# Spacing the first two tiles' table gathers on the GpSimd queue with fills of an extra SBUF buffer

A Trainium2 kernel in raw Bass, reviewed for correctness before it was run.

## The reference

~~~python
import numpy as np
import jax
import jax.numpy as jnp
def _softmax(x, axis=-1):
    return jax.nn.softmax(x, axis=axis)
def _gelu(x):
    return jax.nn.gelu(x, approximate=True)
def _silu(x):
    return jax.nn.silu(x)
def _sigmoid(x):
    return jax.nn.sigmoid(x)
def _layernorm(x, axis=-1, eps=1e-05):
    m = jnp.mean(x, axis=axis, keepdims=True)
    v = jnp.var(x, axis=axis, keepdims=True)
    return (x - m) / jnp.sqrt(v + eps)
def _scatter_add(tgt, idx, src, axis=0):
    return tgt.at[idx].add(src)
def _segment_sum(src, seg, n):
    return jax.ops.segment_sum(src, seg, n)
kernel_name = 'mk_dlrm_tower_d1_rec_r8_7f3dee'
def setup_inputs(seed: int=0):
    np.random.seed(seed)
    _w = jnp.asarray
    def _rec_inputs():
        import jax
        import jax.numpy as jnp
        _tk = jax.random.key(seed)
        ids = jnp.stack([jax.random.randint(jax.random.fold_in(_tk, 200 + f), (2048,), 0, v, jnp.int32) for f, v in enumerate([125000, 1000, 12500, 1000, 1000, 1250, 12500, 1250, 12500, 1000, 12500, 1000, 1250, 1250, 12500, 1250, 1250, 1000, 1000, 1250, 1250, 12500, 12500, 1250, 1250, 12500])], axis=1)
        tbl_0 = 0.05 * jax.random.normal(jax.random.fold_in(_tk, 500 + 0), (125000, 128), jnp.float32)
        tbl_1 = 0.05 * jax.random.normal(jax.random.fold_in(_tk, 500 + 1), (1000, 128), jnp.float32)
        tbl_2 = 0.05 * jax.random.normal(jax.random.fold_in(_tk, 500 + 2), (12500, 128), jnp.float32)
        tbl_3 = 0.05 * jax.random.normal(jax.random.fold_in(_tk, 500 + 3), (1000, 128), jnp.float32)
        tbl_4 = 0.05 * jax.random.normal(jax.random.fold_in(_tk, 500 + 4), (1000, 128), jnp.float32)
        tbl_5 = 0.05 * jax.random.normal(jax.random.fold_in(_tk, 500 + 5), (1250, 128), jnp.float32)
        tbl_6 = 0.05 * jax.random.normal(jax.random.fold_in(_tk, 500 + 6), (12500, 128), jnp.float32)
        tbl_7 = 0.05 * jax.random.normal(jax.random.fold_in(_tk, 500 + 7), (1250, 128), jnp.float32)
        tbl_8 = 0.05 * jax.random.normal(jax.random.fold_in(_tk, 500 + 8), (12500, 128), jnp.float32)
        tbl_9 = 0.05 * jax.random.normal(jax.random.fold_in(_tk, 500 + 9), (1000, 128), jnp.float32)
        tbl_10 = 0.05 * jax.random.normal(jax.random.fold_in(_tk, 500 + 10), (12500, 128), jnp.float32)
        tbl_11 = 0.05 * jax.random.normal(jax.random.fold_in(_tk, 500 + 11), (1000, 128), jnp.float32)
        tbl_12 = 0.05 * jax.random.normal(jax.random.fold_in(_tk, 500 + 12), (1250, 128), jnp.float32)
        tbl_13 = 0.05 * jax.random.normal(jax.random.fold_in(_tk, 500 + 13), (1250, 128), jnp.float32)
        tbl_14 = 0.05 * jax.random.normal(jax.random.fold_in(_tk, 500 + 14), (12500, 128), jnp.float32)
        tbl_15 = 0.05 * jax.random.normal(jax.random.fold_in(_tk, 500 + 15), (1250, 128), jnp.float32)
        tbl_16 = 0.05 * jax.random.normal(jax.random.fold_in(_tk, 500 + 16), (1250, 128), jnp.float32)
        tbl_17 = 0.05 * jax.random.normal(jax.random.fold_in(_tk, 500 + 17), (1000, 128), jnp.float32)
        tbl_18 = 0.05 * jax.random.normal(jax.random.fold_in(_tk, 500 + 18), (1000, 128), jnp.float32)
        tbl_19 = 0.05 * jax.random.normal(jax.random.fold_in(_tk, 500 + 19), (1250, 128), jnp.float32)
        tbl_20 = 0.05 * jax.random.normal(jax.random.fold_in(_tk, 500 + 20), (1250, 128), jnp.float32)
        tbl_21 = 0.05 * jax.random.normal(jax.random.fold_in(_tk, 500 + 21), (12500, 128), jnp.float32)
        tbl_22 = 0.05 * jax.random.normal(jax.random.fold_in(_tk, 500 + 22), (12500, 128), jnp.float32)
        tbl_23 = 0.05 * jax.random.normal(jax.random.fold_in(_tk, 500 + 23), (1250, 128), jnp.float32)
        tbl_24 = 0.05 * jax.random.normal(jax.random.fold_in(_tk, 500 + 24), (1250, 128), jnp.float32)
        tbl_25 = 0.05 * jax.random.normal(jax.random.fold_in(_tk, 500 + 25), (12500, 128), jnp.float32)
        _rk = jax.random.fold_in(_tk, 7)
        r_dense_features = -0.000292821 + 1.00034 * jax.random.normal(jax.random.fold_in(_rk, 101), (2048, 128), jnp.float32)
        W_top1 = 0.0405887 * jax.random.normal(jax.random.fold_in(_tk, 801), (607, 512), jnp.float32)
        W_top2 = 0.0441942 * jax.random.normal(jax.random.fold_in(_tk, 802), (512, 256), jnp.float32)
        W_top3 = 0.0625 * jax.random.normal(jax.random.fold_in(_tk, 803), (256, 1), jnp.float32)
        b_top1 = jnp.zeros((512,), jnp.float32)
        b_top2 = jnp.zeros((256,), jnp.float32)
        return (r_dense_features, ids, tbl_0, tbl_1, tbl_2, tbl_3, tbl_4, tbl_5, tbl_6, tbl_7, tbl_8, tbl_9, tbl_10, tbl_11, tbl_12, tbl_13, tbl_14, tbl_15, tbl_16, tbl_17, tbl_18, tbl_19, tbl_20, tbl_21, tbl_22, tbl_23, tbl_24, tbl_25, W_top1, b_top1, W_top2, b_top2, W_top3)
    r_dense_features, ids, tbl_0, tbl_1, tbl_2, tbl_3, tbl_4, tbl_5, tbl_6, tbl_7, tbl_8, tbl_9, tbl_10, tbl_11, tbl_12, tbl_13, tbl_14, tbl_15, tbl_16, tbl_17, tbl_18, tbl_19, tbl_20, tbl_21, tbl_22, tbl_23, tbl_24, tbl_25, W_top1, b_top1, W_top2, b_top2, W_top3 = _rec_inputs()
    def _L0_rec_setup():
        import jax, jax.numpy as jnp
        import numpy as np
        F = 26
        _TRIU_I, _TRIU_J = np.triu_indices(F + 1, k=1)
        key = jax.random.key(seed)
        k1, k2 = jax.random.split(key)
        B, D = (4096, 128)
        dense_features = jax.random.normal(k1, (B, D), dtype=jnp.float32)
        sparse_features = jax.random.normal(k2, (B, F, D), dtype=jnp.float32)
        return {'dense_features': dense_features, 'sparse_features': sparse_features}
    _L0_rec_all = _L0_rec_setup()
    _L0_rec_in = {k: v for k, v in _L0_rec_all.items() if k in ()}
    del _L0_rec_all
    return {'r_dense_features': r_dense_features, 'ids': ids, 'tbl_0': tbl_0, 'tbl_1': tbl_1, 'tbl_2': tbl_2, 'tbl_3': tbl_3, 'tbl_4': tbl_4, 'tbl_5': tbl_5, 'tbl_6': tbl_6, 'tbl_7': tbl_7, 'tbl_8': tbl_8, 'tbl_9': tbl_9, 'tbl_10': tbl_10, 'tbl_11': tbl_11, 'tbl_12': tbl_12, 'tbl_13': tbl_13, 'tbl_14': tbl_14, 'tbl_15': tbl_15, 'tbl_16': tbl_16, 'tbl_17': tbl_17, 'tbl_18': tbl_18, 'tbl_19': tbl_19, 'tbl_20': tbl_20, 'tbl_21': tbl_21, 'tbl_22': tbl_22, 'tbl_23': tbl_23, 'tbl_24': tbl_24, 'tbl_25': tbl_25, 'W_top1': W_top1, 'b_top1': b_top1, 'W_top2': W_top2, 'b_top2': b_top2, 'W_top3': W_top3}
def reference(r_dense_features, ids, tbl_0, tbl_1, tbl_2, tbl_3, tbl_4, tbl_5, tbl_6, tbl_7, tbl_8, tbl_9, tbl_10, tbl_11, tbl_12, tbl_13, tbl_14, tbl_15, tbl_16, tbl_17, tbl_18, tbl_19, tbl_20, tbl_21, tbl_22, tbl_23, tbl_24, tbl_25, W_top1, b_top1, W_top2, b_top2, W_top3):
    import jax
    import jax.numpy as jnp
    def _L0_rec_ref(dense_features, sparse_features):
        import jax, jax.numpy as jnp
        import numpy as np
        F = 26
        _TRIU_I, _TRIU_J = np.triu_indices(F + 1, k=1)
        combined = jnp.concatenate([dense_features[:, None, :], sparse_features], axis=1)
        interactions = jnp.einsum('bfd,bgd->bfg', combined, combined)
        interactions_flat = interactions[:, _TRIU_I, _TRIU_J]
        return jnp.concatenate([dense_features, interactions_flat], axis=1)
    e = jnp.stack([tbl_0[ids[:, 0]], tbl_1[ids[:, 1]], tbl_2[ids[:, 2]], tbl_3[ids[:, 3]], tbl_4[ids[:, 4]], tbl_5[ids[:, 5]], tbl_6[ids[:, 6]], tbl_7[ids[:, 7]], tbl_8[ids[:, 8]], tbl_9[ids[:, 9]], tbl_10[ids[:, 10]], tbl_11[ids[:, 11]], tbl_12[ids[:, 12]], tbl_13[ids[:, 13]], tbl_14[ids[:, 14]], tbl_15[ids[:, 15]], tbl_16[ids[:, 16]], tbl_17[ids[:, 17]], tbl_18[ids[:, 18]], tbl_19[ids[:, 19]], tbl_20[ids[:, 20]], tbl_21[ids[:, 21]], tbl_22[ids[:, 22]], tbl_23[ids[:, 23]], tbl_24[ids[:, 24]], tbl_25[ids[:, 25]]], axis=1)
    z = _L0_rec_ref(r_dense_features, e)
    z = z.reshape(z.shape[0], -1)
    h = jnp.concatenate([z, r_dense_features], axis=1)
    h = jnp.maximum(h @ W_top1 + b_top1, 0.0)
    h = jnp.maximum(h @ W_top2 + b_top2, 0.0)
    y = h @ W_top3
    return y
_drawn_inputs = setup_inputs
def setup_inputs(seed=0):
    import zlib
    import numpy as np
    out = dict(_drawn_inputs(seed))
    spreads = {'b_top1': (0.0, 0.1), 'b_top2': (0.0, 0.1)}
    factors = {}
    for name, (base, spread) in spreads.items():
        noise = np.random.default_rng([zlib.crc32(name.encode()), seed]).standard_normal(out[name].shape)
        drawn = base * np.exp(spread * noise) if base else spread * noise
        out[name] = jnp.asarray(drawn.astype(out[name].dtype))
    for name, factor in factors.items():
        out[name] = (out[name] * factor).astype(out[name].dtype)
    return out
~~~

## The kernel before

This version passed the check below.

~~~python
import concourse.bass as bass
from concourse import mybir
from contextlib import ExitStack
P = 128
TABLES = 26
F = TABLES + 1
HALF = F // 2
QUAD = 32
QUADS = P // QUAD
GROUP = 4
LOOKED_UP = 10
GATHERED = TABLES - LOOKED_UP
GROUPS = -(-GATHERED // GROUP)
LOOK_GROUPS = -(-LOOKED_UP // 2)
COLS = 4
DENSE_PAIRS = 4
COL_LOADS = -(-LOOKED_UP // COLS)
LOOK_FIRST = 3
SLOTS = 3
EARLY = 3
PACE_LEAD = 0.7
PIECES = 8
FLIP_BANKS = 3
MARK_CHUNKS = 28
FEAT_PITCH = 28
F_PER_CHUNK = 9
CHUNKS = F // F_PER_CHUNK
CHUNK = F_PER_CHUNK * HALF
G_EXT = F + HALF
BANK = 512
def pair_index(i, j):
    return i * F - i * (i + 1) // 2 + (j - i - 1)
def feature_order(table_rows):
    by_size = sorted(range(TABLES), key=lambda t: table_rows[t])
    small = by_size[:LOOKED_UP]
    return [t for t in range(TABLES) if t not in small] + small
def row_chunk(rows):
    return max(r for r in range(1, P + 1) if rows % r == 0)
def tower(nc, dense_columns, ids_by_sample, ids_in_pairs, row_numbers, tables, small_rows, eye, w1_pairs, w1, b1,
          w2, b2, w3, out):
    fp32, fp32r, i32 = mybir.dt.float32, mybir.dt.float32r, mybir.dt.int32
    ALU = mybir.AluOpType
    ACT = mybir.ActivationFunctionType
    batch, H1, H2 = dense_columns.shape[1], w1.shape[1], w2.shape[1]
    tiles = batch // P
    pairs = tiles // 2
    H1C, H2C = H1 // P, H2 // P
    PAIRS = F * (F - 1) // 2
    order = feature_order([t.shape[0] for t in tables])
    small = [tables[t] for t in order[GATHERED:]]
    R = [row_chunk(t.shape[0]) for t in small]
    N_CHUNKS = [t.shape[0] // r for t, r in zip(small, R)]
    MAX_CHUNKS = max(N_CHUNKS)
    FIRST_CHUNK = [sum(N_CHUNKS[:s]) for s in range(LOOKED_UP)]
    HALVES = 2 * LOOKED_UP
    SIZES = [n // 2 for n in N_CHUNKS for _ in range(2)]
    MARKS_AT = []
    for size in SIZES:
        at = MARKS_AT[-1] + SIZES[len(MARKS_AT) - 1] if MARKS_AT else 0
        MARKS_AT.append(at if at + size <= MARK_CHUNKS else 0)
    def marks_meet(g, h):
        a, b = MARKS_AT[g], MARKS_AT[h]
        return a < b + SIZES[h] and b < a + SIZES[g]
    MARKS_BACK = [min(back for back in range(1, HALVES + 1) if marks_meet((h - back) % HALVES, h))
                  for h in range(HALVES)]
    AHEAD = max(h for h in range(1, HALVES + 1) if sum(SIZES[:h]) <= MARK_CHUNKS)
    assert H1C == GROUPS == 4 and H2C == 2 and PIECES == 2 * GROUPS
    ctx = ExitStack()
    with ctx:
        def sb(name, shape, dt=fp32):
            return ctx.enter_context(nc.sbuf_tensor(name, shape, dt))
        def pb(name, shape):
            return ctx.enter_context(nc.psum_tensor(name, shape, fp32))
        def sem(name):
            return ctx.enter_context(nc.semaphore(name))
        idx = sb("idx", [P, tiles, TABLES], i32)
        dense_sb = sb("dense_sb", [P, DENSE_PAIRS, 2 * P])
        emb = sb("emb", [P, SLOTS, GATHERED * P])
        hi = [sb(f"hi_{s}", [P, N_CHUNKS[s], P], fp32r) for s in range(LOOKED_UP)]
        lo = [sb(f"lo_{s}", [P, N_CHUNKS[s], P], fp32r) for s in range(LOOKED_UP)]
        row_no = sb("row_no", [P, LOOKED_UP, MAX_CHUNKS])
        id_cols = sb("id_cols", [P, LOOKED_UP, 2 * P], mybir.dt.int16)
        marks = sb("marks", [P, MARK_CHUNKS, 2 * P], fp32r)
        ident = sb("ident", [P, P])
        feats = sb("feats", [P, 2, P, FEAT_PITCH])
        dots = sb("dots", [P, G_EXT * QUAD])
        pair_dots = sb("pair_dots", [P, F, HALF])
        xT = sb("xT", [P, CHUNKS, 2, P])
        w1p_sb = sb("w1p_sb", [P, CHUNKS, H1])
        w1d_sb = sb("w1d_sb", [P, H1])
        w2_sb = sb("w2_sb", [P, H1C, H2])
        w3_sb = sb("w3_sb", [P, H2C])
        b1_sb = sb("b1_sb", [P, H1C])
        b2_sb = sb("b2_sb", [P, H2C])
        hT = sb("hT", [P, H1C + H2C, 2 * P])
        y_sb = sb("y_sb", [1, 2 * P])
        h1T, h2T = hT[:, 0:H1C, :], hT[:, H1C:H1C + H2C, :]
        IN_FEATS = 5
        whole = feats[:, :, :, :].rearrange("d u p f -> d (u p f)")
        places = [whole[:, MAX_CHUNKS * P * s:MAX_CHUNKS * P * (s + 1)].rearrange("p (c d) -> p c d", d=P)
                  for s in range(IN_FEATS)]
        places += [dots[:, :].rearrange("p (c d) -> p c d", d=P),
                   w2_sb[:, :, :].rearrange("p c (u d) -> p (c u) d", d=P),
                   hT[:, :, :].rearrange("p c (u d) -> p (c u) d", d=P),
                   w1p_sb[:, :, :].rearrange("p c (u d) -> p (c u) d", d=P)]
        PLACES = len(places)
        w1b_sb = xT[:, :, :, :].rearrange("p c u s -> p (c u s)")[:, 0:H1]
        def place(s):
            return s if s < PLACES else (IN_FEATS, PLACES - 2, PLACES - 1)[s - PLACES]
        def waiting(s):
            return places[place(s)][:, 0:N_CHUNKS[s], :]
        flip_ps = pb("flip_ps", [P, FLIP_BANKS, GROUP, P])
        gram_ps = pb("gram_ps", [P, QUAD, QUAD])
        pairs_ps = pb("pairs_ps", [P, CHUNKS, P])
        mlp_ps = pb("mlp_ps", [P, 2, BANK])
        s_idx = [sem("first_idx_loaded"), sem("idx_loaded")]
        s_ident = sem("ident_loaded")
        s_weights = sem("weights_loaded")
        s_w1_parts = sem("w1_dense_parts_loaded")
        s_raw = [sem(f"raw_table_loaded_{v}") for v in range(PLACES)]
        s_rows = sem("row_numbers_loaded")
        s_cols = [sem(f"id_columns_loaded_{g}") for g in range(COL_LOADS)]
        s_emb = [[sem(f"gathered_{v}_{k}") for k in range(GROUPS)] for v in range(SLOTS)]
        s_dense = [sem(f"dense_loaded_{b}") for b in range(2)]
        s_dense_kept = sem("pairs_dense_kept")
        s_zeroed = sem("gram_psum_zeroed")
        s_hi = sem("tables_hi")
        s_lo = sem("tables_lo")
        s_marked = sem("half_tables_marked")
        s_looked = sem("half_tables_looked_up")
        s_flip = sem("groups_flipped")
        s_kept = [sem("even_tiles_groups_kept"), sem("odd_tiles_groups_kept")]
        s_found = sem("looked_up_groups_kept")
        s_gram = sem("gram_pieces")
        s_blocks = sem("dots_transposed")
        s_unroll = sem("tiles_unrolled")
        s_pairs = sem("tiles_paired")
        s_xT = sem("tiles_in_xT")
        s_w1d = sem("w1_dense_summed")
        s_mm = sem("mlp_products")
        s_act = sem("mlp_activations")
        s_out = sem("out_stored")
        block = ctx.enter_context(nc.Block())
        def features_in(k):
            return range(1 + GROUP * k, 1 + min(GROUP * (k + 1), GATHERED))
        def columns_in(g):
            return slice(COLS * g, min(COLS * (g + 1), LOOKED_UP))
        def looked_in(k):
            return range(2 * k, min(2 * k + 2, LOOKED_UP))
        turns = []
        for i in range(pairs):
            early = LOOK_FIRST
            turns += [("look", i, k) for k in range(early)]
            turns += [("flip", 2 * i, k) for k in range(GROUPS)] if i < EARLY else []
            turns += [("look", i, k) for k in range(early, LOOK_GROUPS)]
            turns += [("flip", 2 * i + 1, k) for k in range(GROUPS)]
            turns += [("flip", 2 * i + 2, k) for k in range(GROUPS)] if EARLY <= i + 1 < pairs else []
        turn_of = {what: m for m, what in enumerate(turns)}
        def turn_look(i, k):
            return turn_of["look", i, k]
        def turn_flip(t, k):
            return turn_of["flip", t, k]
        emptied_by = {turn_look(i, k): (s_found, LOOK_GROUPS * i + k + 1)
                      for i in range(pairs) for k in range(LOOK_GROUPS)}
        emptied_by |= {turn_flip(t, k): (s_kept[t % 2], GROUPS * (t // 2) + k + 1)
                       for t in range(tiles) for k in range(GROUPS)}
        STEPS = H1C + H2C + 1
        def places_of(i):
            def looks(h):
                return s_looked, HALVES * i + h + 1, 1.15
            def part_of_layers(q):
                return [(s_mm, STEPS * (i - 1) + q + 1, 1.9)] if i else []
            def piece(t, part):
                return s_gram, PIECES * t + part + 1, 0.4
            def flips(t, k):
                return [(s_flip, GROUPS * t + k + 1, 0.7)] if t % 2 or EARLY <= t // 2 < pairs else []
            even, odd, following = 2 * i, 2 * i + 1, 2 * i + 2
            places = [looks(h) for h in range(HALVES)] + part_of_layers(0)
            for k in range(GROUPS):
                places += [piece(even, 2 * k)] + flips(odd, k) + [piece(even, 2 * k + 1)] + part_of_layers(k + 1)
            places += [piece(odd, 0)] + flips(following, 0) + [piece(odd, 1)] + flips(following, 1)
            places += [piece(odd, 2), piece(odd, 3)] + part_of_layers(H1C + 1) + [piece(odd, 4)]
            places += flips(following, 2) + [piece(odd, 5)] + flips(following, 3) + [piece(odd, 6)]
            return places + part_of_layers(H1C + H2C) + [piece(odd, 7)]
        reached = []
        for i in range(pairs):
            spent, whole_pair = 0, sum(place[2] for place in places_of(i))
            for signal, value, length in places_of(i):
                spent += length
                reached.append((i + spent / whole_pair, signal, value))
        def pace(t, n):
            due = (GATHERED * t + n) / (2 * GATHERED) - PACE_LEAD
            behind = [place[1:] for place in reached if place[0] <= due]
            return behind[-1] if behind else None
        @block.sync
        def _(sp):
            def load_columns(i, of, g=0):
                sp.dma_start(id_cols[:, of, :], ids_in_pairs[i:i + 1, of, :].broadcast_to(
                    [P, of.stop - of.start, 2 * P])).then_inc(s_cols[g], 16)
            def load_table(s):
                sp.dma_start(waiting(s), small_rows[:, FIRST_CHUNK[s]:FIRST_CHUNK[s] + N_CHUNKS[s], :]
                             ).then_inc(s_raw[place(s)], 16)
            def load_dense(i, n):
                sp.dma_start(dense_sb[:, i % DENSE_PAIRS:i % DENSE_PAIRS + n, :],
                             dense_columns[:, 2 * P * i:2 * P * (i + n)].rearrange("d (i n) -> d i n", i=n)
                             ).then_inc(s_dense[i // 2 % 2], 16)
            def store(i):
                sp.wait_ge(s_act, STEPS * (i + 1))
                sp.dma_start(out[2 * P * i:2 * P * (i + 1), :].rearrange("p o -> o p"),
                             y_sb[:, :]).then_inc(s_out, 16)
            sp.dma_start(idx[:, 0, :], ids_by_sample[:, 0, :]).then_inc(s_idx[0], 16)
            load_columns(0, columns_in(0))
            load_table(0)
            sp.dma_start(row_no[:, :, :], row_numbers).then_inc(s_rows, 16)
            load_table(1)
            sp.dma_start(idx[:, 1:tiles, :], ids_by_sample[:, 1:tiles, :]).then_inc(s_idx[1], 16)
            sp.dma_start(ident[:, :], eye).then_inc(s_ident, 16)
            for s in range(2, LOOKED_UP):
                if s % COLS == 0:
                    load_columns(0, columns_in(s // COLS), s // COLS)
                if s == PLACES:
                    load_dense(0, 2)
                    load_dense(2, 2)
                    sp.dma_start(w1d_sb[:, :], w1[0:P, :]).then_inc(s_w1_parts, 16)
                    sp.dma_start(w1b_sb, w1[P + PAIRS:2 * P + PAIRS, :]).then_inc(s_w1_parts, 16)
                if s >= PLACES:
                    sp.wait_ge(s_lo, place(s) + 1)
                load_table(s)
            sp.dma_start(w3_sb[:, :], w3).then_inc(s_weights, 16)
            sp.dma_start(b1_sb[:, :], b1).then_inc(s_weights, 16)
            sp.dma_start(b2_sb[:, :], b2).then_inc(s_weights, 16)
            sp.wait_ge(s_lo, LOOKED_UP)
            sp.dma_start(w2_sb[:, :, :], w2.rearrange("(c p) n -> p c n", p=P)).then_inc(s_weights, 16)
            sp.dma_start(w1p_sb[0:CHUNK, :, :], w1_pairs).then_inc(s_weights, 16)
            for i in range(1, pairs):
                sp.wait_ge(s_marked, HALVES * i)
                load_columns(i, slice(0, LOOKED_UP))
                if i >= 2:
                    store(i - 2)
                if DENSE_PAIRS <= i + 1 < pairs and i % 2:
                    sp.wait_ge(s_mm, STEPS * (i + 2 - DENSE_PAIRS) + H1C)
                    load_dense(i + 1, 2)
            store(pairs - 2)
            store(pairs - 1)
            sp.wait_ge(s_out, 16 * pairs)
        @block.gpsimd
        def _(pool):
            for t in range(tiles):
                v = t % SLOTS
                if t < 2:
                    pool.wait_ge(s_idx[t], 16)
                for k in range(GROUPS):
                    if t >= SLOTS:
                        pool.wait_ge(s_flip, GROUPS * (t - SLOTS) + k + 1)
                    for f in features_in(k):
                        if pace(t, f - 1):
                            pool.wait_ge(*pace(t, f - 1))
                        nc.gpsimd.indirect_dma_start(
                            emb[:, v, (f - 1) * P:f * P], None, tables[order[f - 1]][:, :],
                            bass.IndirectOffsetOnAxis(ap=idx[:, t, order[f - 1]:order[f - 1] + 1], axis=0),
                        ).then_inc(s_emb[v][k], 16)
        @block.tensor
        def _(pe):
            def await_bank(m):
                if m >= FLIP_BANKS:
                    pe.wait_ge(*emptied_by[m - FLIP_BANKS])
            def flip(t, k):
                v, m = t % SLOTS, turn_flip(t, k)
                await_bank(m)
                pe.wait_ge(s_emb[v][k], 16 * len(features_in(k)) * (t // SLOTS + 1))
                for f in features_in(k):
                    last = nc.tensor.transpose(flip_ps[:, m % FLIP_BANKS, (f - 1) % GROUP, :], emb[:, v, (f - 1) * P:f * P],
                                               ident[:, :])
                last.then_inc(s_flip, 1)
            def look_up(i, k):
                m = turn_look(i, k)
                await_bank(m)
                for s in looked_in(k):
                    half = N_CHUNKS[s] // 2
                    if i == 0:
                        pe.wait_ge(s_lo, s + 1)
                    for x in range(2):
                        h = 2 * s + x
                        pe.wait_ge(s_marked, HALVES * i + h + 1)
                        for c in range(half):
                            for part in (hi, lo):
                                last = nc.tensor.matmul(
                                    flip_ps[:, m % FLIP_BANKS, 2 * (s % 2):2 * (s % 2) + 2, :],
                                    part[s][0:R[s], half * x + c, :],
                                    marks[0:R[s], MARKS_AT[h] + c, :],
                                    start=(x == 0 and c == 0 and part is hi),
                                    stop=(x == 1 and c == half - 1 and part is lo))
                        last.then_inc(s_looked, 1)
            def gram(t, part):
                u = t % 2
                if part == 0:
                    pe.wait_ge(s_kept[u], GROUPS * (t // 2 + 1))
                    pe.wait_ge(s_found, LOOK_GROUPS * (t // 2 + 1))
                    pe.wait_ge(s_dense_kept, t // 2 + 1)
                    if t:
                        pe.wait_ge(s_blocks, 2 * t)
                for n in range(QUAD // PIECES * part, QUAD // PIECES * (part + 1)):
                    for j in range(QUADS):
                        row = feats[:, u, QUAD * j + n, 0:F]
                        last = nc.tensor.matmul(gram_ps[QUAD * j:QUAD * j + F, n, 0:F], row, row,
                                                start=True, stop=True)
                last.then_inc(s_gram, 1)
            def pair_rows(t):
                pe.wait_ge(s_unroll, t + 1)
                if t:
                    pe.wait_ge(s_xT, t)
                rows = pair_dots[:, :, :].rearrange("p f k -> p (f k)")
                for c in range(CHUNKS):
                    last = nc.tensor.transpose(pairs_ps[0:CHUNK, c, :], rows[:, CHUNK * c:CHUNK * (c + 1)],
                                               ident[:, :])
                last.then_inc(s_pairs, 1)
            def layer(i, q):
                bank = mlp_ps[:, q % 2, 0:2 * P]
                if q == 0:
                    pe.wait_ge(s_xT, 2 * i + 2)
                if q != 1 and (i or q):
                    pe.wait_ge(s_act, STEPS * i + max(q - 1, 0))
                if q < H1C:
                    for c in range(CHUNKS):
                        nc.tensor.matmul(bank, w1p_sb[0:CHUNK, c, q * P:(q + 1) * P],
                                         xT[0:CHUNK, c, :, :], start=(c == 0), stop=False)
                    last = nc.tensor.matmul(bank, w1d_sb[:, q * P:(q + 1) * P],
                                            dense_sb[:, i % DENSE_PAIRS, :], start=False, stop=True)
                else:
                    for c in range(H1C):
                        if q == H1C:
                            pe.wait_ge(s_act, STEPS * i + c + 1)
                        last = nc.tensor.matmul(bank, w2_sb[:, c, (q - H1C) * P:(q - H1C + 1) * P],
                                                h1T[:, c, :], start=(c == 0), stop=(c == H1C - 1))
                last.then_inc(s_mm, 1)
            def third_layer(i):
                for c in range(H2C):
                    pe.wait_ge(s_act, STEPS * i + H1C + c + 1)
                    last = nc.tensor.matmul(mlp_ps[0:1, 0, 0:2 * P], w3_sb[:, c:c + 1], h2T[:, c, :],
                                            start=(c == 0), stop=(c == H2C - 1))
                last.then_inc(s_mm, 1)
            def looking_up(i, groups=range(LOOK_GROUPS)):
                for k in groups:
                    look_up(i, k)
                    if i and k == 1:
                        pair_rows(2 * i - 1)
            def grams(t, part):
                gram(t, part)
                flip(t + 1, part // 2)
                gram(t, part + 1)
            def even_gram(i):
                layer(i - 1, 0)
                for k in range(GROUPS):
                    gram(2 * i, 2 * k)
                    flip(2 * i + 1, k)
                    gram(2 * i, 2 * k + 1)
                    if k + 1 < H1C:
                        layer(i - 1, k + 1)
            def odd_gram(i):
                def next_flip(k):
                    if i + 1 >= EARLY:
                        flip(2 * i + 2, k)
                layer(i - 1, H1C)
                gram(2 * i + 1, 0)
                next_flip(0)
                gram(2 * i + 1, 1)
                next_flip(1)
                gram(2 * i + 1, 2)
                pair_rows(2 * i)
                gram(2 * i + 1, 3)
                layer(i - 1, H1C + 1)
                gram(2 * i + 1, 4)
                next_flip(2)
                gram(2 * i + 1, 5)
                next_flip(3)
                gram(2 * i + 1, 6)
                third_layer(i - 1)
                gram(2 * i + 1, 7)
            pe.wait_ge(s_zeroed, 1)
            last = pairs - 1
            for i in range(pairs):
                looking_up(i, range(LOOK_FIRST))
                if i == 0:
                    pe.wait_ge(s_ident, 16)
                if i < EARLY:
                    for k in range(GROUPS):
                        flip(2 * i, k)
                looking_up(i, range(LOOK_FIRST, LOOK_GROUPS))
                if i == 0:
                    for part in range(0, PIECES, 2):
                        grams(0, part)
                    for part in range(PIECES):
                        gram(1, part)
                    pair_rows(0)
                    continue
                if i == 1:
                    pe.wait_ge(s_weights, 16 * 5)
                    pe.wait_ge(s_w1d, 1)
                even_gram(i)
                if i < last:
                    odd_gram(i)
            layer(last - 1, H1C)
            for part in range(PIECES):
                gram(tiles - 1, part)
                if part == 3:
                    pair_rows(tiles - 2)
            layer(last - 1, H1C + 1)
            pair_rows(tiles - 1)
            third_layer(last - 1)
            for q in range(H1C + H2C):
                layer(last, q)
            third_layer(last)
        def keep_flipped(engine, copy, t, k):
            u, m, n = t % 2, turn_flip(t, k), len(features_in(k))
            engine.wait_ge(s_flip, GROUPS * t + k + 1)
            copy(feats[:, u, :, 1 + GROUP * k:1 + GROUP * k + n],
                 flip_ps[:, m % FLIP_BANKS, 0:n, :].rearrange("d f p -> d p f")).then_inc(s_kept[u], 1)
        @block.vector
        def _(dve):
            def lay_out(t):
                dve.wait_ge(s_gram, PIECES * (t + 1))
                if t:
                    dve.wait_ge(s_unroll, t)
                for g0, n in ((0, F), (F, HALF)):
                    nc.vector.transpose(
                        dots[:, g0 * QUAD:(g0 + n) * QUAD].rearrange("p (g f) -> p g f", f=QUAD),
                        gram_ps[:, :, 0:n].rearrange("p n g -> p g n")).then_inc(s_blocks, 1)
                dve.wait_ge(s_blocks, 2 * (t + 1))
                if t:
                    dve.wait_ge(s_pairs, t)
                src = bass.AP(tensor=dots, offset=QUAD, ap=[[G_EXT * QUAD, P], [QUAD + 1, F], [QUAD, HALF]])
                nc.vector.tensor_copy(pair_dots[:, :, :], src).then_inc(s_unroll, 1)
            def mark(i, h):
                s, x = h // 2, h % 2
                half = N_CHUNKS[s] // 2
                if h == 0 or i == 0 and h % (2 * COLS) == 0:
                    dve.wait_ge(s_cols[s // COLS], 16 * (i + 1))
                g = HALVES * i + h
                if g >= MARKS_BACK[h]:
                    dve.wait_ge(s_looked, g - MARKS_BACK[h] + 1)
                for c in range(half):
                    last = nc.vector.tensor_scalar(
                        marks[0:R[s], MARKS_AT[h] + c, :], id_cols[0:R[s], s, :],
                        row_no[0:R[s], s, half * x + c:half * x + c + 1], None, ALU.is_equal)
                last.then_inc(s_marked, 1)
            def split_lo(s):
                dve.wait_ge(s_hi, s + 1)
                nc.vector.tensor_tensor(lo[s][0:R[s], :, :], waiting(s)[0:R[s], :, :], hi[s][0:R[s], :, :].bitcast(fp32),
                                        ALU.subtract).then_inc(s_lo, 1)
            nc.vector.memset(gram_ps[:, :, :], 0.0).then_inc(s_zeroed, 1)
            for s in range(LOOKED_UP):
                split_lo(s)
                if s == 0:
                    dve.wait_ge(s_rows, 16)
                mark(0, 2 * s)
                mark(0, 2 * s + 1)
            dve.wait_ge(s_w1_parts, 16 * 2)
            nc.vector.tensor_tensor(w1d_sb[:, :], w1d_sb[:, :], w1b_sb, ALU.add).then_inc(s_w1d, 1)
            for h in range(4):
                mark(1, h)
            lay_out(0)
            for i in range(1, pairs):
                lay_out(2 * i - 1)
                for h in range(4 if i == 1 else AHEAD, HALVES):
                    mark(i, h)
                lay_out(2 * i)
                if i + 1 < pairs:
                    for h in range(AHEAD):
                        mark(i + 1, h)
            lay_out(tiles - 1)
        @block.scalar
        def _(act):
            def keep(t, k):
                keep_flipped(act, nc.scalar.copy, t, k)
            def keep_looked(i, k):
                m, f, n = turn_look(i, k), 1 + GATHERED + 2 * k, len(looked_in(k))
                act.wait_ge(s_looked, 2 * (LOOKED_UP * i + looked_in(k)[-1] + 1))
                nc.scalar.copy(feats[:, :, :, f:f + n].rearrange("d u p f -> d f u p"),
                               flip_ps[:, m % FLIP_BANKS, 0:2 * n, :].rearrange("d (f u) p -> d f u p", u=2)
                               ).then_inc(s_found, 1)
            def keep_dense(i):
                act.wait_ge(s_dense[i // 2 % 2], 16 * (i // DENSE_PAIRS + 1))
                if i:
                    act.wait_ge(s_gram, PIECES * 2 * i)
                nc.scalar.copy(feats[:, :, :, 0], dense_sb[:, i % DENSE_PAIRS, :].rearrange(
                    "d (u p) -> d u p", u=2)).then_inc(s_dense_kept, 1)
            def keep_pairs(t):
                if t >= 2:
                    act.wait_ge(s_mm, STEPS * (t // 2 - 1) + H1C)
                act.wait_ge(s_pairs, t + 1)
                nc.scalar.copy(xT[0:CHUNK, :, t % 2, :], pairs_ps[0:CHUNK, :, :]).then_inc(s_xT, 1)
            def activate(i, chunks):
                for q in chunks:
                    act.wait_ge(s_mm, STEPS * i + q + 1)
                    h, b, c = (h1T, b1_sb, q) if q < H1C else (h2T, b2_sb, q - H1C)
                    nc.scalar.activation(h[:, c, :], mlp_ps[:, q % 2, 0:2 * P], ACT.Relu,
                                         bias=b[:, c:c + 1]).then_inc(s_act, 1)
            def keep_y(i):
                act.wait_ge(s_mm, STEPS * (i + 1))
                if i:
                    act.wait_ge(s_out, 16 * i)
                nc.scalar.copy(y_sb[:, :], mlp_ps[0:1, 0, 0:2 * P]).then_inc(s_act, 1)
            def keep_lookups(i, groups):
                for k in groups:
                    keep_looked(i, k)
                    if i and k == 0:
                        keep_dense(i)
                    if i and k == 1:
                        keep_pairs(2 * i - 1)
            def keep_all(t, groups=range(GROUPS)):
                for k in groups:
                    keep(t, k)
            for s in range(LOOKED_UP):
                act.wait_ge(s_raw[place(s)], 16 * (1 if s < PLACES else 2))
                nc.scalar.copy(hi[s][0:R[s], :, :], waiting(s)[0:R[s], :, :]).then_inc(s_hi, 1)
                if s == IN_FEATS + 1:
                    act.wait_ge(s_lo, IN_FEATS)
                    keep_looked(0, 0)
                if s == IN_FEATS + 3:
                    keep_looked(0, 1)
            keep_looked(0, 2)
            keep_dense(0)
            for i in range(pairs):
                if i:
                    keep_lookups(i, range(LOOK_FIRST))
                if i < EARLY:
                    keep_all(2 * i)
                keep_lookups(i, range(LOOK_FIRST, LOOK_GROUPS))
                if i == 0:
                    keep_all(1)
                    keep_pairs(0)
                    continue
                if i == 1:
                    act.wait_ge(s_weights, 16 * 5)
                for k in range(GROUPS):
                    activate(i - 1, range(k, k + 1))
                    keep_all(2 * i + 1, range(k, k + 1))
                activate(i - 1, range(H1C, H1C + 1))
                if i + 1 < pairs:
                    if i + 1 >= EARLY:
                        keep_all(2 * i + 2, range(0, 2))
                    keep_pairs(2 * i)
                    activate(i - 1, range(H1C + 1, H1C + H2C))
                    if i + 1 >= EARLY:
                        keep_all(2 * i + 2, range(2, GROUPS))
                    keep_y(i - 1)
            keep_pairs(tiles - 2)
            activate(pairs - 2, range(H1C + 1, H1C + H2C))
            keep_pairs(tiles - 1)
            keep_y(pairs - 2)
            activate(pairs - 1, range(H1C + H2C))
            keep_y(pairs - 1)
def kernel(**inputs):
    import numpy as np
    import concourse.bacc as bacc
    from concourse.bass_utils import run_bass_kernel_spmd
    nc = bacc.Bacc("TRN2", target_bir_lowering=False, num_devices=1)
    arrays = {}
    def dram(name, a):
        a = np.ascontiguousarray(a)
        arrays[name] = a
        return nc.dram_tensor(name, a.shape, mybir.dt.from_np(a.dtype), kind="ExternalInput").ap()
    dense = np.asarray(inputs["r_dense_features"])
    ids_a = np.asarray(inputs["ids"])
    tables = [dram(f"tbl_{f}", inputs[f"tbl_{f}"]) for f in range(TABLES)]
    order = feature_order([t.shape[0] for t in tables])
    small = order[GATHERED:]
    tiles = dense.shape[0] // P
    ids_by_sample = dram("ids_by_sample", ids_a.reshape(tiles, P, TABLES).transpose(1, 0, 2))
    ids_in_pairs = np.ascontiguousarray(ids_a[:, small].reshape(tiles // 2, 2 * P, LOOKED_UP).transpose(0, 2, 1))
    ids_in_pairs = ids_in_pairs.view(np.int16)[:, :, ::2]
    n_chunks = np.array([tables[t].shape[0] // row_chunk(tables[t].shape[0]) for t in small])
    chunk = np.arange(n_chunks.max())
    row_numbers = (np.arange(P)[:, None, None] * n_chunks[:, None] + chunk).astype(np.float32)
    w1 = np.asarray(inputs["W_top1"])
    place = [0] + [t + 1 for t in order]
    rows = np.empty((F_PER_CHUNK, HALF, CHUNKS), np.int64)
    for f in range(F):
        for k in range(1, HALF + 1):
            i, j = sorted((place[f], place[(f + k) % F]))
            rows[f % F_PER_CHUNK, k - 1, f // F_PER_CHUNK] = P + pair_index(i, j)
    w1_pairs = w1[rows.reshape(CHUNK, CHUNKS)]
    small_rows = np.zeros((P, n_chunks.sum(), P), np.float32)
    for s, t in enumerate(small):
        rows_of = np.asarray(inputs[f"tbl_{t}"]).reshape(-1, n_chunks[s], P)
        small_rows[0:len(rows_of), n_chunks[:s].sum():n_chunks[:s + 1].sum(), :] = rows_of
    def columns(a):
        return np.asarray(a).reshape(-1, P).T
    out = nc.dram_tensor("out_y", (dense.shape[0], 1), mybir.dt.float32, kind="ExternalOutput").ap()
    tower(nc, dram("dense_columns", dense.T), ids_by_sample, dram("ids_in_pairs", ids_in_pairs), dram("row_numbers", row_numbers), tables,
          dram("small_rows", small_rows), dram("eye", np.eye(P, dtype=np.float32)), dram("w1_pairs", w1_pairs),
          dram("w1", w1), dram("b1", columns(inputs["b_top1"])), dram("w2", inputs["W_top2"]),
          dram("b2", columns(inputs["b_top2"])), dram("w3", columns(inputs["W_top3"])), out)
    r = run_bass_kernel_spmd(nc, [arrays], core_ids=[0])
    return r.results[0]["out_y"]
~~~

## The change

The gathers of the first two tiles are issued while the small tables, ids and weights are still loading, and they compete for the same DMA engines. The change gives the GpSimd queue a short piece of its own work after each of these gathers: a fill of a 384-column fp32 buffer that nothing else uses. The early gathers are thereby spread out and the start-up loads finish sooner. Later tiles keep their existing pacing by semaphores, and no result depends on the fill.

~~~diff
--- before.py
+++ after.py
@@ -18,8 +18,9 @@
 LOOK_FIRST = 3
 SLOTS = 3
 EARLY = 3
 PACE_LEAD = 0.7
+PAUSE_FIRST = 384
 PIECES = 8
 FLIP_BANKS = 3
 MARK_CHUNKS = 28
 FEAT_PITCH = 28
@@ -81,8 +82,9 @@
         row_no = sb("row_no", [P, LOOKED_UP, MAX_CHUNKS])
         id_cols = sb("id_cols", [P, LOOKED_UP, 2 * P], mybir.dt.int16)
         marks = sb("marks", [P, MARK_CHUNKS, 2 * P], fp32r)
         ident = sb("ident", [P, P])
+        pause = sb("pause", [P, PAUSE_FIRST])
         feats = sb("feats", [P, 2, P, FEAT_PITCH])
         dots = sb("dots", [P, G_EXT * QUAD])
         pair_dots = sb("pair_dots", [P, F, HALF])
         xT = sb("xT", [P, CHUNKS, 2, P])
@@ -258,8 +260,10 @@
                         nc.gpsimd.indirect_dma_start(
                             emb[:, v, (f - 1) * P:f * P], None, tables[order[f - 1]][:, :],
                             bass.IndirectOffsetOnAxis(ap=idx[:, t, order[f - 1]:order[f - 1] + 1], axis=0),
                         ).then_inc(s_emb[v][k], 16)
+                        if t < 2:
+                            nc.gpsimd.memset(pause[:, :], 0.0)
         @block.tensor
         def _(pe):
             def await_bank(m):
                 if m >= FLIP_BANKS:
~~~

## The check

The check is the build for the chip, then a run in the instruction-level simulator with its race detector on. The run must end, and the outputs must be finite and agree with the reference within bounds. The ways it can end:

A. it passes
B. a data race: two accesses to the same memory (SBUF, PSUM or DRAM) that nothing orders, a PSUM bank conflict among them
C. a semaphore race: a wait that different increments can meet, or an increment or clear that is not ordered with a wait and can change what the wait sees
D. deadlock or hang: instructions wait on each other for ever, whether the build finds the cycle, the simulator stops, or the run times out
E. NaN or inf turns up in an output or on the way
F. wrong values: finite, but they differ from the reference by more than the check allows
G. a read of memory that was never written or still holds another tile's data, or an access out of bounds
H. the build refuses the kernel: no space, an operand or instruction that the hardware rules do not allow, or a check of the builder such as low-precision accumulation
I. the chip stops the program with an error

## The review, before the run

**`pause`, who touches it.** The only accesses are `nc.gpsimd.memset(pause[:, :], 0.0)`, run under `if t < 2`. That gives 2 tiles × 16 gathered features = 32 fills of the same bytes. No engine or DMA reads the buffer. The name is distinct and the tensor lives until `ctx` closes, so it shares bytes with nothing. `places` covers only `feats`, `dots`, `w2_sb`, `hT` and `w1p_sb`.

**Write after write on one engine.** This place deserves the least trust. None of the 32 fills has `then_inc`, and no wait stands between them except the `s_idx` wait at the start of tile 1 and an occasional pace wait on another engine's semaphore. Program order on the Pool queue is all that orders them.

The Trainium skill's GPSIMD Engine Reference says consecutive Pool instructions are not a barrier between cores. It also says core k always serves partitions 16k to 16k+15. Each byte is therefore rewritten by the same core in its own order with the same zero, and nothing is read across cores. The hazard it describes is a read of another core's partitions, which is absent here.

A detector that demands a semaphore for every same-engine overlap would still object. The old code gives some reason for worry: `dve.wait_ge(s_unroll, t)` guards a same-engine overwrite of `dots`. That code has no unguarded overwrite on Pool that would settle the matter.

**SBUF space.** Bytes per partition before the change, with 8 chunks for seven small tables and 10 for three (86 chunks):
- `hi` and `lo`: 44032 each.
- `marks` and `feats`: 28672 each.
- `emb`: 24576.
- `w1p_sb` and `hT`: 6144 each.
- `id_cols` and `dots`: 5120 each.
- `dense_sb` and `w2_sb`: 4096 each.
- `xT` 3072, `w1d_sb` 2048, `idx` 1664, `pair_dots` 1404, `y_sb` 1024, `ident` 512, `row_no` 400, and 32 for the small vectors.

The sum is 210860. `pause` adds 384 × 4 = 1536, giving 212396. Rounding small tensors up to 32 bytes adds about 84, giving 212480. The SBUF page gives about 208 KiB usable, which is 212992. Roughly 500 bytes remain for any builder constants. This is tight but fits. A width of 512 would have landed on the limit.

**Addresses.** `pause` is allocated before `feats` and moves later tensors by 1536 bytes, a multiple of 32. The hand-built pattern on `dots` uses offsets within its tensor: 32 + 26·33 + 12·32 = 1274, below 1280. It is unaffected.

**Semaphore counts.** The gather still ends in `.then_inc(s_emb[v][k], 16)`. The fill follows as a separate statement and takes no increment away. With 4 features per group, `flip` waits for 64·(t // SLOTS + 1), as before. No new semaphore or wait exists.

**Deadlock.** A fill waits for nothing, so it can only delay Pool. Pace waits in the first two tiles begin at t = 1, n = 8 with `s_looked` ≥ 1 and reach about 7 by n = 15. The first lookups need `s_lo` and `s_marked`, which come from ACT, DVE and SP loads and not from gathers. No cycle appears.

**Reuse of `emb`.** Tiles 0 and 1 fill slots 0 and 1 for the first time. From tile 3 on, `pool.wait_ge(s_flip, GROUPS * (t - SLOTS) + k + 1)` guards reuse, unchanged. Slower gathers cannot break it, because PE waits on `s_emb`.

**Operands and engine.** The memset is fp32, 128 partitions, into SBUF and not PSUM, which GpSimd may write. The call form is the ordinary one. VectorE contention for the shared SBUF port changes timing only.

**Uninitialised reads and numerics.** `pause` is never read. All arithmetic, `marks`, lookups and layers are untouched, so values stay as in the passing version.

The remaining doubt is whether repeated unsignalled Pool writes are reported. Same engine, same cores and in-order queue argue against it.

Chances: A 55%, B 32%, C 1%, D 1%, E 0.5%, F 1%, G 1%, H 8%, I 0.5%.

Forecast: A

## The result

The version failed with a data race.

~~~text
RaceCondition: Single-core race (core 0)
WRITE(pause) without proper synchronization with prior op WRITE(pause) which is Pool instruction #6, but this WRITE is only synchronized with Pool instructions through #4.
Prior Instruction I-121 :  PL Memset out=[dt.float32@pause_set:[[384, 128], [1, 384]]] mode=Const constant=0 
Current Instruction I-125 :  PL Memset out=[dt.float32@pause_set:[[384, 128], [1, 384]]] mode=Const constant=0 
~~~

## The repair

A later version passed the same check. Against the failing version:

~~~diff
--- before.py
+++ after.py
@@ -116,6 +116,7 @@
         pairs_ps = pb("pairs_ps", [P, CHUNKS, P])
         mlp_ps = pb("mlp_ps", [P, 2, BANK])
         s_idx = [sem("first_idx_loaded"), sem("idx_loaded")]
+        s_paused = sem("pauses_over")
         s_ident = sem("ident_loaded")
         s_weights = sem("weights_loaded")
         s_w1_parts = sem("w1_dense_parts_loaded")
@@ -257,12 +258,14 @@
                     for f in features_in(k):
                         if pace(t, f - 1):
                             pool.wait_ge(*pace(t, f - 1))
+                        if t < 2 and (t, f) != (0, 1):
+                            pool.wait_ge(s_paused, GATHERED * t + f - 1)
                         nc.gpsimd.indirect_dma_start(
                             emb[:, v, (f - 1) * P:f * P], None, tables[order[f - 1]][:, :],
                             bass.IndirectOffsetOnAxis(ap=idx[:, t, order[f - 1]:order[f - 1] + 1], axis=0),
                         ).then_inc(s_emb[v][k], 16)
                         if t < 2:
-                            nc.gpsimd.memset(pause[:, :], 0.0)
+                            nc.gpsimd.memset(pause[:, :], 0.0).then_inc(s_paused, 1)
         @block.tensor
         def _(pe):
             def await_bank(m):
~~~

## Which parts matter

Each of these was run through the same check:

- only the part of the repair at lines 119 to 119 (from `s_ident = sem("ident_loaded")`) of the failing version: failed with a data race, as before
- the repair without its part at lines 260 to 260 (from `nc.gpsimd.indirect_dma_start(`) of the failing version: failed with a data race, as before
- the repair without its part at lines 265 to 265 (from `nc.gpsimd.memset(pause[:, :], 0.0)`) of the failing version: deadlocked ("DeadlockException: Deadlock detected! / simulate(): machine quiescent with 36 timeline(s) still parked — deadlock: /   core 0 I-124: parked on SemWait { wait: SyncWait { sync_type: semaphore, id: 102, ant_name: Some("pauses_over"), wait_mode: sem_ge_imm, wait_value: Some(1), wait_reg: None }, receive_overhead_ns: 8 }")

## Why

**The fault.** The change adds `nc.gpsimd.memset(pause[:, :], 0.0)` under `if t < 2`, after each gather. With `GATHERED` = 16 that makes 32 fills of the same 384 columns on all 128 partitions. No fill carries `.then_inc`, and here no wait between the fills learns that a fill has completed.

The waits that Pool does meet in these two tiles concern other work. `pool.wait_ge(s_idx[t], 16)` waits for a load of ids. `pace` gives no wait for t = 0, because `due` is at most 15/32 − 0.7, which is negative. For t = 1 its first wait comes at n = 8, where `due` is 0.05 and the first entry of `reached` lies at 1.15/32.2, about 0.036. That wait is on `s_looked`, which PE raises. The `s_flip` wait needs `t >= SLOTS` and so never applies here.

One fill therefore follows another with only a gather, and in tile 1 sometimes a wait on other work, between them on the queue. The message names such a pair: a memset of `pause` (I-125) against a prior memset of the same bytes (I-121). It says that the prior write is Pool instruction #6, while the current write is synchronized with Pool instructions only "through #4". Being later in the same engine's queue did not count as order.

**The repair.** `s_paused` is declared, each fill ends in `.then_inc(s_paused, 1)`, and a gather of the first two tiles is preceded by `pool.wait_ge(s_paused, GATHERED * t + f - 1)`. Before gather (t, f) exactly 16·t + f − 1 fills have been issued: 1 at (0, 2), 16 at (1, 1) and 31 at (1, 16). The wait asks for all of them. Gather (0, 1) is left out because its value would be 0. Each fill stands behind a gather that stands behind the completion of every earlier fill, so no two fills are in flight together.

**What the parts show.** The declaration alone failed with the same race. The repair without the wait, so with the declaration and the increment, also failed with the race: signalling completion orders nothing until something waits for it. The repair without the increment deadlocked, parked on `pauses_over` with wait value 1. Only t = 0, f = 2 asks for 1. In code order the first fill comes before that wait, but without its increment it raises nothing, and no other line raises `s_paused`. The wait and the increment are both needed, and both use the declared semaphore. The repair has no unrelated line.

**Cure or silence.** The repair really orders the writes. The bytes of `pause` would not differ, since every fill writes zero and nothing reads the buffer.

**Not settled.** The run does not show what Pool instructions #4 and #6 count, nor why synchronization reached #4. It reports one pair only. Whether the wait would do as well between the gather and the fill, or whether a separate slice of `pause` for each fill would pass, was not run.

## On a chip

No wrong output follows from the code: every fill writes the same zero to the same bytes, and nothing reads `pause`, so the objection is the checker's. The Trainium skill's GPSIMD Engine Reference has each core write its own 16 partitions in every instruction, but says that completion gates only what waits on the semaphore and does not hold back the next Pool instruction. So the page does not show that one fill as a whole is ordered before the next. The page also says that a core starts the next instruction when it finishes its share of the last, so it does not show two writes to one byte changing places; no chip run is shown.

## The review in hindsight

The review named the cause and chose another letter. It found the 32 fills without `then_inc`, marked them as deserving the least trust and gave B 32%, then settled on A.

The step that went wrong is "Same engine, same cores and in-order queue argue against it." It let queue order weigh as order between two writes, which the checker did not accept here. The argument before it, "rewritten by the same core in its own order with the same zero", shows that the result is harmless. That is a different question from whether a semaphore orders the accesses.

The review had contrary evidence in hand. It quoted `dve.wait_ge(s_unroll, t)`, and `lay_out` also has `dve.wait_ge(s_blocks, 2 * (t + 1))` between DVE's transposes into `dots` and DVE's own read of them. The passing version spends waits on order within one engine. It offers no unguarded overwrite on Pool as a counterexample, as the review itself said.

The SBUF estimate agrees with a run that built. The pace-wait counts follow from the code. The failing run stopped at the race and so does not test for a cycle, but the repaired version, which keeps the fills and adds waits, ended without one.

## What to carry to other kernels

When an instruction off TensorE is added that writes a scratch buffer again and again, treat each rewrite as an access that needs a wait or an explicit drain, even on one engine, with equal values and no reader. Check that each write, or the last of a run of writes on that engine as in `mark`, signals its completion and that something ahead of the next rewrite waits for that count, unless an explicit drain orders them. The runs show that in this kernel an increment without a wait still races, and a wait without the increment deadlocks.
